# A change to a kernel

A Trainium2 kernel in raw Bass. Each change is traced through the code before it is run; then its result is given, and at the end why.

## The inputs

From the reference program:

~~~python
kernel_name = 'mk_seq_postln_d1_jaxref_r8_c61703'
_drawn_inputs = setup_inputs
def setup_inputs(seed: int=0):
    np.random.seed(seed)
    _w = jnp.asarray
    def _L0_attn_setup():
        import jax, jax.numpy as jnp
        import numpy as np
        D_MODEL = 256
        N_HEADS = 16
        HEAD_DIM = D_MODEL // N_HEADS
        ROPE_THETA = 10000.0
        BATCH = 2
        SEQ_LEN = 256
        def _apply_rope(x):
            S = x.shape[2]
            inv_freq = 1.0 / ROPE_THETA ** (jnp.arange(0, HEAD_DIM, 2, dtype=jnp.float32) / HEAD_DIM)
            t = jnp.arange(S, dtype=jnp.float32)
            freqs = jnp.outer(t, inv_freq)
            cos = jnp.cos(freqs)
            sin = jnp.sin(freqs)
            x1 = x[..., 0::2]
            x2 = x[..., 1::2]
            rot = jnp.stack([x1 * cos - x2 * sin, x1 * sin + x2 * cos], axis=-1)
            return rot.reshape(x.shape)
        key = jax.random.key(seed)
        ks = jax.random.split(key, 5)
        scale = 1.0 / np.sqrt(D_MODEL)
        x = jax.random.normal(ks[0], (BATCH, SEQ_LEN, D_MODEL), dtype=jnp.float32)
        Wq = jax.random.normal(ks[1], (D_MODEL, D_MODEL), dtype=jnp.float32) * scale
        Wk = jax.random.normal(ks[2], (D_MODEL, D_MODEL), dtype=jnp.float32) * scale
        Wv = jax.random.normal(ks[3], (D_MODEL, D_MODEL), dtype=jnp.float32) * scale
        Wo = jax.random.normal(ks[4], (D_MODEL, D_MODEL), dtype=jnp.float32) * scale
        return {'x': x, 'Wq': Wq, 'Wk': Wk, 'Wv': Wv, 'Wo': Wo}
    _L0_attn_in = _L0_attn_setup()
    def _L0_ffn_setup():
        import jax, jax.numpy as jnp
        import numpy as np
        def _sparsify_2to4(h):
            B, S, I = h.shape
            g = h.reshape(B, S, I // 4, 4)
            a = jnp.abs(g)
            _, idx = jax.lax.top_k(a, 2)
            pos = jnp.arange(4)
            mask = (pos == idx[..., 0:1]) | (pos == idx[..., 1:2])
            return (g * mask.astype(g.dtype)).reshape(B, S, I)
        key = jax.random.key(seed)
        k1, k2, k3, k4 = jax.random.split(key, 4)
        B, S, H, I = (4, 256, 256, 1024)
        x = jax.random.normal(k1, (B, S, H), dtype=jnp.float32)
        w_gate = jax.random.normal(k2, (H, I), dtype=jnp.float32) / np.sqrt(H)
        w_up = jax.random.normal(k3, (H, I), dtype=jnp.float32) / np.sqrt(H)
        w_down = jax.random.normal(k4, (I, H), dtype=jnp.float32) / np.sqrt(I)
        return {'x': x, 'w_gate': w_gate, 'w_up': w_up, 'w_down': w_down}
    _L0_ffn_in = _L0_ffn_setup()
    _d = {'L0_attn_x': _L0_attn_in['x'], 'L0_attn_Wq': _L0_attn_in['Wq'], 'L0_attn_Wk': _L0_attn_in['Wk'], 'L0_attn_Wv': _L0_attn_in['Wv'], 'L0_attn_Wo': _L0_attn_in['Wo'], 'L0_ffn_w_gate': _L0_ffn_in['w_gate'], 'L0_ffn_w_up': _L0_ffn_in['w_up'], 'L0_ffn_w_down': _L0_ffn_in['w_down']}
    _x0 = _d['L0_attn_x']
    _d['L0_attn_x'] = jax.random.normal(jax.random.fold_in(jax.random.key(seed), 1), (8, 512, 256), dtype=_x0.dtype)
    del _x0
    return _d
def setup_inputs(seed=0):
    import zlib
    import numpy as np
    out = dict(_drawn_inputs(seed))
    spreads = {}
    factors = {}
    for name, (base, spread) in spreads.items():
        noise = np.random.default_rng([zlib.crc32(name.encode()), seed]).standard_normal(out[name].shape)
        drawn = base * np.exp(spread * noise) if base else spread * noise
        out[name] = jnp.asarray(drawn.astype(out[name].dtype))
    for name, factor in factors.items():
        out[name] = (out[name] * factor).astype(out[name].dtype)
    return out
~~~

## The kernel

This version passes the check below. Parts that the changes do not touch are left out, as marked.

~~~python
import itertools
from contextlib import ExitStack
import concourse.bass as bass
from concourse import mybir
f32 = mybir.dt.float32
f32r = mybir.dt.float32r
bf16 = mybir.dt.bfloat16
ALU = mybir.AluOpType
ACT = mybir.ActivationFunctionType
AX = mybir.AxisListType
P = 128
B, S, D = 8, 512, 256
H, DH = 16, 16
I = 1024
NT = S // P
NC = D // P
HH = H // 2
EPS = 1e-5
NEG = -1e30
G4 = 4
NG = H // G4
ROWS = 64
ROWS_MAX = 3 * DH
ROWS_EXP = 3 * DH + 2
SLOTS = 20
STEPS = 20
FILLS = 20
Q3, Q02, Q1 = range(3)
FILL_KIND = [(0, Q3), (0, Q02), (1, Q3), (1, Q02), (0, Q1)]
FILL_AT = -25
WTILE = [0, 2, 1, 3]
WIN = 3
FIRST = {Q3: 9, Q02: 2, Q1: 6}
MISC = [
    ("Wo", 1, 40), ("V", 0, -18), ("V", 1, -18), ("O", 0, 23), ("V", 2, -16), ("V", 3, -16), ("O", 1, 25), ("O", 2, 25),
    ("O", 3, 27), ("QK", 0, -51), ("QK", 1, -50), ("aT", 0, 32), ("aT", 1, 32), ("QK", 2, -46), ("nm", 0, -5),
    ("QK", 3, -43), ("Wo", 0, 39),
]
V_FIRST, V_LAST = 0, 3
PV_FIRST_AT, PV_REST_AT = 3, 6
ROPE_AT = [-50, -50, -49, -48, -48, -47, -45, -42, -41, -41, -40, -40]
HIGH_AT, LOW_AT = [-47, -45, -40, -39], [-46, -44, -38, -37]
HIGH_2_AT, LOW_2_AT = [-40, -39, -37, -36], [-39, -38, -36, -35]
SPLIT_AT = [-54, -53]
QUARTER_AT = [-33, -30, -25, -20]
FIRST_FILLS = 5
PROLOGUE = [
    ("QK", 0, 0), ("QK", 0, 1), ("QK", 0, 2), ("QK", 0, 3), ("R", 0, 0), ("R", 0, 1), ("R", 0, 2), ("R", 0, 3),
    ("C", 0, 0), ("C", 0, 1), ("F", 0, 0), ("QK", 1, 0), ("R", 0, 4), ("F", 0, 1), ("R", 0, 5), ("QK", 1, 1),
    ("F", 0, 2), ("R", 0, 6), ("F", 0, 3), ("R", 0, 7), ("F", 0, 4), ("H", 1, 0), ("QK", 1, 2), ("V", 0, 0), ("V", 0, 1),
    ("F", 0, 5), ("R", 0, 8), ("F", 0, 6), ("R", 0, 9), ("H", 1, 1), ("QK", 1, 3), ("F", 0, 7),
    ("R", 0, 10), ("F", 0, 8), ("R", 0, 11), ("F", 0, 9), ("V", 0, 2), ("V", 0, 3), ("H", 1, 2),
    ("F", 0, 10), ("R", 0, 12), ("F", 0, 11), ("R", 0, 13), ("H", 1, 3), ("F", 0, 12), ("R", 0, 14),
    ("F", 0, 13), ("R", 0, 15), *[("F", 0, f) for f in range(14, FILLS)], ("QK", 2, 0), ("nm", 0, 0),
    ("F", 1, 0), ("QK", 2, 1), ("F", 1, 1), ("F", 1, 2), ("QK", 2, 2), ("F", 1, 3), ("F", 1, 4), ("QK", 2, 3),
]
LOW_1_AFTER = [4, 8, 10]
PLACE_AT = [-4, -3]
LN_AT = [47, 48]
G_FROM, G_TO = 0, SLOTS * (B - 1) + 51
WARM_UP = 40
IDLE_AT, IDLE = [-31, -30, -26, -23, -18, -16, -11, -10, -6, -4, -2, -1], 2
X_AT = [-5, -3, 5, 9]
WEIGHTS_AT, X1_AT = -28, -18
SPLIT_W_AT = [-14, -13, -12, -11, -9, -8, -7, -6, -4, -3, -2, -1, 0, 0, 1, 1]
TILE_AT = [(part, k, at) for (k, part), at in zip(itertools.product(range(8), range(2)),
                                                  [2, 4, 5, 7, 8, 9, 10, 12, 13, 14, 20, 21, 25, 27, 32, 33])]
# ... lines 68 to 74 stand in the diff
        return None
    return SLOTS * b + next(at for o, n, at in MISC if (o, n) == (op, i))
def batch_at(g, at):
    b, r = divmod(g - at, SLOTS)
    return b if r == 0 and 0 <= b < B else None
def batches_of(g, op, i, later=0):
    return [b for b in range(B) if slot_of(op, b, i) == g - later]
def part_at(g, usual, second, later=0):
    return [(b, i) for b in range(2, B) for i in range(4) if SLOTS * b + (second if b == 2 else usual)[i] == g - later]
def misc_at(g):
    return [(op, b, i) for op, i, _ in MISC for b in batches_of(g, op, i)] + [
        ("X", B - 1, i) for i, at in enumerate(X_AT) if g == SLOTS * (B - 1) + at]
def last_at(g, table):
    return [n for n, at in enumerate(table) if g == SLOTS * (B - 1) + at]
def bank_uses():
    order = [x for x in PROLOGUE if x[0] not in "FH"] + [x for g in range(G_FROM, G_TO) for x in misc_at(g)]
    return {x: (n % 3, n // 3 + 1) for n, x in enumerate(order)}
USES = bank_uses()
def wait_apart(engine, spare, semaphore, value):
    engine.wait_ge(semaphore, value)
    if not isinstance(value, int):
        engine.sem_inc(spare, 1)
class Shared:
    def __init__(self, nc, ctx):
        def sb(name, shape, dt=f32):
            return ctx.enter_context(nc.sbuf_tensor(name, shape, dt))
        def sem(name):
            return ctx.enter_context(nc.semaphore(name))
        def stack(pair):
            flat = pair[:].rearrange("p l c k q -> p (l c k q)")
            return flat.rearrange("p (hh n) -> p hh n", n=S)
        self.nc = nc
        self.v_sb0 = sb("v_sb0", [P, NT, H, 32])
        self.qk_rot = sb("qk_rot", [P, NT, 2 * D])
        self.xT_sb = sb("xT_sb", [P, NC, S])
        self.qk_raw = sb("qk_raw", [P, 2, 2 * D])
        self.ident = sb("ident", [P, P])
        self.y_sb = sb("y_sb", [P, NT, D])
        self.gate, self.up = [sb(n, [P, 2, NC, NK, P], f32r) for n in ("w_gate_parts", "w_up_parts")]
        self.q_st0, self.k_st0 = stack(self.gate), stack(self.up)
        self.q_st1, self.k_st1 = [sb(n, [P, HH, S], f32r) for n in ("q_st1", "k_st1")]
        self.xh = [sb(f"xh{i}", [P, NC, S], f32r) for i in range(2)]
        self.xl = [sb(f"xl{i}", [P, NC, S], f32r) for i in range(2)]
        self.x1h_odd = sb("x1h_odd", [P, NC, S], f32r)
        self.part_h = sb("part_h", [P, 4, S], f32r)
        self.prob13 = sb("prob13", [P, 4, S])
        self.oT_sb0 = sb("oT_sb0", [P, NG, S])
        self.cos_sin = sb("cos_sin", [P, 2, S])
        self.mx_ps = ctx.enter_context(nc.psum_tensor("mx_ps", [P, 2, S], f32))
        self.ex_ps = ctx.enter_context(nc.psum_tensor("ex_ps", [P, 2, S], f32))
        self.pv_ps = ctx.enter_context(nc.psum_tensor("pv_ps", [P, S], f32))
        self.mi_ps = [ctx.enter_context(nc.psum_tensor(f"mi_ps{i}", [P, S], f32)) for i in range(3)]
        self.x1h = [self.xh[1][:], self.x1h_odd[:]]
        self.x1l = [t[:] for t in self.xl]
        self.h = [self.v_sb0[:].rearrange("p t h c -> p t (h c)"), self.qk_rot[:]]
        self.mag = [self.part_h[:].bitcast(f32), self.prob13[:]]
        halves = self.oT_sb0[:].rearrange("p g n -> p (g n)").bitcast(bf16).rearrange("p (a k n) -> p a k n", a=2, n=S)
        self.c_x, self.c_yz = halves[:, 0], halves[:, 1]
        self.c_st = self.cos_sin[:].rearrange("p g n -> p (g n)").bitcast(bf16).rearrange("p (k n) -> p k n", n=S)
        self.x1_out = sem("x1_out")
        self.weights_in = sem("ffn_weights_in")
        self.xr_in = sem("xr_in")
        self.w_parts = sem("w_parts")
        self.xt_done = sem("xt_done")
        self.xt_h = sem("xt_h")
        self.xt_l = sem("xt_l")
        self.g_done = sem("g_done")
        self.u_done = sem("u_done")
        self.silu_s = sem("silu_s")
        self.h_s = sem("h_s")
        self.mag_s = sem("mag_s")
        self.cmp_s = sem("cmp_s")
        self.hm_hs = sem("hm_hs")
        self.hm_ls = [sem(f"hm_ls{a}") for a in range(HALVES)]
        self.x_in = sem("x_in")
        self.hm_h0, self.hm_l0 = self.q_st1, self.k_st1
    def xr(self):
        return self.xh[0][:].rearrange("p c n -> p (c n)").rearrange("p (t d) -> p t d", d=D).bitcast(f32)
    def raw_weights(self):
        gate, up = [h.rearrange("p (c n) m -> p c (n m)", c=NC) for h in (self.part_h[:].bitcast(f32), self.qk_rot[:])]
# ... lines 155 to 176 left out
    def compare(self, dve, b, a, q):
        nc, h, c_yz, cmp_s = self.nc, self.h[a], self.c_yz, self.cmp_s
        base = CMP * (HALVES * b + a)
        tok = slice(0, S)
        if q == 0:
            dve.wait_ge(self.mag_s, NK * b + 4 * a + 4)
            if not (isinstance(b, int) and b == 0 and a == 0):
                dve.wait_ge(cmp_s, base)
            self.compare_firsts(a, tok)
        elif q == 1:
            self.compare_rest(dve, a, tok, base)
        elif q == 2:
            self.count_and_keep(dve, tok, base)
        else:
            dve.wait_ge(cmp_s, base + 10)
            for r in range(2):
                nc.vector.tensor_tensor(h[:, 2 * r:2 * r + 2, :], h[:, 2 * r:2 * r + 2, :],
                                        c_yz[:, 2 * r:2 * r + 2, :], ALU.mult).then_inc(cmp_s, 1)
def attention_phase(nc, x, xT, wqkvT, woT, cos, sin, ffn_weights, q_parts, k_parts, x1, shared):
    ctx = ExitStack()
    with ctx:
# ... lines 198 to 225 left out
        ones = shared.y_sb[0:2, 0:2, :].rearrange("p t d -> p (t d)")
# ... lines 227 to 234 left out
        y_sb = shared.y_sb
# ... lines 236 to 366 left out
        def _(sp):
# ... lines 368 to 407 left out
            def load_x(b):
# ... lines 409 to 412 left out
                sp.dma_start(y_sb[:], x[b].rearrange("(t p) d -> p t d", p=P)).then_inc(x_in, 16)
            def store_x1(b):
                sp.wait_ge(ln, NT * (b + 1))
                sp.dma_start(x1[b].rearrange("(t p) d -> p t d", p=P), y_sb[:]).then_inc(x1_out, 16)
# ... lines 417 to 436 left out
            for g in range(G_FROM, G_TO):
                for b, i in part_at(g, LOW_AT, LOW_2_AT, later=1):
                    spill_part(b, i)
                for j in range(NG):
                    for b in range(2, B):
                        if g == SLOTS * b + QUARTER_AT[j]:
# ... lines 443 to 449 left out
                if g == SLOTS * (B - 1) + WEIGHTS_AT:
                    load_ffn_weights()
                if g == SLOTS * (B - 1) + X1_AT:
                    load_xr(0)
                if g == SLOTS * (B - 1) + X_AT[1] + 1:
                    load_xr(1)
        @block.gpsimd
        def _(pool):
# ... lines 458 to 530 left out
            for g in range(G_FROM, G_TO):
# ... lines 532 to 538 left out
                if 0 <= g < SLOTS * B:
                    mask(g // SLOTS, g % SLOTS)
                if (b := batch_at(g, LN_POOL_AT)) is not None and b < B - 1:
                    layer_norm(b)
                if g == SLOTS * (B - 1) + HIGH_HM_AT + 1:
                    first_low_hm()
        @block.scalar
        def _(act):
# ... lines 547 to 647 left out
            def apply_norm(b, u):
                act.wait_ge(rs, LN_PER * (b + 1))
                for t in (2 * u, 2 * u + 1):
                    nc.scalar.activation(y_sb[:, t, :], y_sb[:, t, :], ACT.Identity, bias=mrstd[:, t:t + 1],
# ... lines 652 to 700 left out
            for g in range(G_FROM, G_TO):
                if 0 <= g < SLOTS * B:
                    exp_step(g // SLOTS, g % SLOTS)
# ... lines 704 to 728 left out
                if g == SLOTS * (B - 1) + HIGH_HM_AT:
# ... lines 730 to 734 left out
        def _(dve):
# ... lines 736 to 817 left out
            def residual(b, u):
                wait_made(dve, "Wo", b, u)
                dve.wait_ge(x_in, 16 * (b + 1))
                y = y_sb[:, 2 * u:2 * u + 2, :]
                nc.vector.tensor_tensor(y, bank_of("Wo", b, u)[:].rearrange("p (t d) -> p t d", t=2), y,
                                        ALU.add).then_inc(evacuated("Wo", b, u), 1)
            def statistics(b, u):
# ... lines 825 to 827 left out
                for t in (2 * u, 2 * u + 1):
                    nc.vector.bn_stats(stats[:, t, :], y_sb[:, t, :]).then_inc(stat, 1)
# ... lines 830 to 837 left out
                part, c = divmod(j, NC)
                pair = (shared.gate, shared.up)[w]
                high, low = [pair[:, i, c, 4 * a:4 * a + 4, :] for i in range(2)]
                raw = shared.raw_weights()[w].rearrange("p c (a q j) -> p c a j q", a=HALVES, j=4)[:, c, a]
                if n == 0:
                    dve.wait_ge(shared.weights_in, 4 * 16)
                dve.wait_ge(ex_done, STEPS * (B - 2) + 5 * (j + 1))
                if part == 0:
                    last = nc.vector.tensor_copy(high, raw)
                else:
                    dve.wait_ge(shared.w_parts, n - 7)
                    last = nc.vector.tensor_tensor(low, raw, high.bitcast(f32), ALU.subtract)
                last.then_inc(shared.w_parts, 1)
            def low_x1(i):
                dve.wait_ge(shared.xt_h, i + 1)
                nc.vector.tensor_tensor(shared.x1l[i // NC][:, i % NC, :], bank_of("X", B - 1, i)[:],
                                        shared.x1h[i // NC][:, i % NC, :].bitcast(f32),
                                        ALU.subtract).then_inc(evacuated("X", B - 1, i), 1)
                dve.sem_inc(shared.xt_l, 1)
            def first_silu(k):
                dve.wait_ge(shared.silu_s, k + 1)
                if k == 0:
                    dve.wait_ge(pv_done, PV_PER * (B - 1))
                elif k == 4:
                    dve.wait_ge(shared.w_parts, 16)
                nc.vector.scalar_tensor_tensor(shared.h[k // 4][:, k % 4, :], tanh_sb[:], 1.0, tile_banks(k)[:, 0, :],
                                               ALU.add, ALU.mult).then_inc(gu_s, 1)
            def first_product(k):
                out = shared.h[k // 4][:, k % 4, :]
                dve.wait_ge(gu_s, k + 1)
                dve.wait_ge(shared.u_done, k + 1)
                nc.vector.scalar_tensor_tensor(out, out, 0.5, tile_banks(k)[:, 1, :], ALU.mult,
                                               ALU.mult).then_inc(shared.h_s, 1)
            for op, b, i in PROLOGUE:
                if op == "QK" and b == 0:
                    for k in range(3):
                        rope_op(dve, nc.vector, b, 3 * i + k)
                    if i == NT - 1:
                        for half in range(2):
                            repeat_last_heads(half)
                elif op == "R":
                    stack_replica(i)
                elif op == "F":
                    block_max(b, i)
                elif op == "nm":
                    negate_max(b)
                    low_nm(b)
            for g in range(G_FROM, G_TO):
                b, f = divmod(g - FILL_AT, SLOTS)
                if 0 <= b < B:
                    block_max(b, f)
                if (b := batch_at(g, -6)) is not None and b > 0:
                    negate_max(b)
                for b, i in part_at(g, LOW_AT, LOW_2_AT):
                    low_part(b, i)
                for b in batches_of(g, "nm", 0, later=1):
                    low_nm(b)
                for t in range(NT):
                    for b in batches_of(g, "O", t, later=1):
                        normalise(b, t)
                for c in range(NC):
                    for b in batches_of(g, "aT", c, later=1):
                        low_aT(b, c)
                for u in range(2):
                    for b in batches_of(g, "Wo", u, later=1):
                        if b < B - 1:
                            residual(b, u)
                            statistics(b, u)
                if (b := batch_at(g, 42)) is not None and b < B - 1:
                    mean_and_variance(b)
                for n in last_at(g, SPLIT_W_AT):
                    split_ffn_weight(n)
                for i in last_at(g - 1, X_AT):
                    low_x1(i)
                for n in last_at(g - 1, [at for _, _, at in TILE_AT]):
                    part, k, _ = TILE_AT[n]
                    (first_silu, first_product)[part](k)
                for q in last_at(g, COMPARE_AT):
                    if q == 0:
                        for t in range(NT):
# ... lines 918 to 925 stand in the diff
                bank, use = USES[op, b, i]
                if use > 1:
                    pe.wait_ge(mi_ev[bank], use - 1)
                return mi_ps[bank]
            def three_terms(out, lh, ll, rh, rl):
                terms = [(a, r, c) for c in range(NC) for a, r in ((lh, rh), (lh, rl), (ll, rh))]
                for n, (a, r, c) in enumerate(terms):
                    last = nc.tensor.matmul(out, a(c), r(c), start=n == 0, stop=n == len(terms) - 1)
                return last
            def project_qk(b, t):
                out = start_bank("QK", b, t)
                if t == 0:
                    pe.wait_ge(x_split, 2 * (b + 1))
                    if b == 0:
                        pe.wait_ge(w_low, 1)
                tok, par = slice(P * t, P * t + P), b % 2
                if b == 0:
                    three_terms(out[:], lambda c: xh[par][:, c, tok], lambda c: xl[par][:, c, tok],
                                lambda c: wqkv_h[:, c, 0:2 * D], lambda c: wqkv_l[:, c, 0:2 * D]).then_inc(
                                    made("QK", b, t), 1)
                else:
                    a, odd = divmod(t, 2)
                    features = slice(D * a + odd, D * a + D, 2)
                    three_terms(out[:], lambda c: wqkv_h[:, c, features], lambda c: wqkv_l[:, c, features],
                                lambda c: xh[par][:, c, :], lambda c: xl[par][:, c, :]).then_inc(made("QK", b, t), 1)
            def project_v(b, t):
                out = start_bank("V", b, t)
                if b == 0 and t == V_FIRST:
                    pe.wait_ge(w_low, 2)
                tok, par = slice(P * t, P * t + P), b % 2
                three_terms(out[:, 0:D], lambda c: xh[par][:, c, tok], lambda c: xl[par][:, c, tok],
                            lambda c: wqkv_h[:, c, 2 * D:], lambda c: wqkv_l[:, c, 2 * D:]).then_inc(
                                made("V", b, t), 1)
            def transpose_table(i):
                out = start_bank("C", 0, i)
                pe.wait_ge(tables, i + 1)
                for t in range(NT):
                    last = nc.tensor.transpose(out[:, P * t:P * t + P],
                                               table_rows[:, i, t].rearrange("p h i -> p (h i)"), ident[:])
                last.then_inc(made("C", 0, i), 1)
            def replicate(i):
                hh, a = divmod(i, 2)
                out = start_bank("R", 0, i)
                if i == 0:
                    pe.wait_ge(fourfold_s, NT - 1)
                    pe.wait_ge(fourfold_d, 1)
                elif i == HH:
                    pe.wait_ge(fourfold_d, 2)
                at = P * (HH * a + hh)
                for t in range(NT):
                    last = nc.tensor.transpose(out[:, P * t:P * t + P], fourfold[t][:, at:at + P], ident[:])
                last.then_inc(made("R", 0, i), 1)
            def transpose_maxima(b):
                out = start_bank("nm", b, 0)
                pe.wait_ge(nm, b + 1)
                for w, t in enumerate(WTILE):
                    last = nc.tensor.transpose(out[0:H, P * t:P * t + P], nmax[:, :, w], ident[:])
                last.then_inc(made("nm", b, 0), 1)
            def output_heads(b, t):
                out = start_bank("O", b, t)
                if t == 0:
                    pe.wait_ge(oT_ev, NG * (b + 1))
                for j in range(NG):
                    last = nc.tensor.transpose(out[:, P * j:P * j + P], oT_sb[b % 2][:, j, P * t:P * t + P], ident[:])
                last.then_inc(made("O", b, t), 1)
            def output_transposes(b, c):
                out = start_bank("aT", b, c)
                if c == 0:
                    for t in range(NT):
                        wait_evacuated(pe, "O", b, t)
                for t in range(NT):
                    last = nc.tensor.transpose(out[:, P * t:P * t + P], attn[:, t, P * c:P * c + P], ident[:])
                last.then_inc(made("aT", b, c), 1)
            def output_product(b, u):
                out = start_bank("Wo", b, u)
                if u == 0:
                    for c in range(NC):
                        wait_evacuated(pe, "aT", b, c)
                    if b == 0:
                        pe.wait_ge(w_low, 3)
# ... lines 1006 to 1158 left out
            for g in range(G_FROM, G_TO):
                b, f = divmod(g - FILL_AT, SLOTS)
# ... lines 1161 to 1163 left out
                if 0 <= g < SLOTS * B:
                    score_step(g // SLOTS, g % SLOTS)
# ... lines 1166 to 1183 left out
DOWN_AFTER = {5: (0,), 6: (1,), 7: (2, 3)}
XT_AFTER = {1: 0, 5: 1}
def ffn_phase(nc, x1, out, shared):
    ctx = ExitStack()
    with ctx:
# ... lines 1189 to 1201 left out
        y_sb = [shared.xT_sb[:].rearrange("p c (t d) -> p (c t) d", d=D), shared.y_sb[:]]
# ... lines 1203 to 1240 left out
        def down_bank(b, t):
            if isinstance(b, int) and b == B - 1:
# ... lines 1243 to 1246 left out
        def _(sp):
# ... lines 1248 to 1250 left out
            def load_y(b, par):
                sp.dma_start(y_sb[par], x1[b].rearrange("(t p) d -> p t d", p=P)).then_inc(y_in, 16)
            def iteration(b, par, X=True, Dn=True):
                if Dn and not (isinstance(b, int) and b == B - 1):
# ... lines 1255 to 1258 left out
                if Dn:
                    if isinstance(b, int) and b == B - 1:
# ... lines 1261 to 1264 left out
                    sp.dma_start(out[b].rearrange("(t p) d -> p t d", p=P), y_sb[par]).then_inc(y_out, 16)
# ... lines 1266 to 1270 left out
            sp.dma_start(x1[B - 1].rearrange("(t p) d -> p t d", p=P), shared.y_sb[:]).then_inc(shared.x1_out, 16)
# ... lines 1272 to 1277 left out
                iteration(b, b % 2, X=False)
        @block.gpsimd
        def _(pool):
            nc.gpsimd.memset(mhalf[:], -0.5).then_inc(const_s, 1)
            pool.wait_ge(const_s, 1)
            def low_hm(b, par):
                pool.wait_ge(hm_hs, HIGHS * b + 2)
                nc.gpsimd.tensor_tensor(hm_l[par][:, 0:4, :], h[0][:], hm_h[par][:, 0:4, :].bitcast(f32),
                                        ALU.subtract).then_inc(hm_ls[0], 1)
            def deviation(b, par):
                wait_apart(pool, spare_pool, mv, NT * (b + 1))
                nc.gpsimd.tensor_scalar(vare[:], meanvar[par][:, :, 1], EPS, None, ALU.add).then_inc(rs, 1)
                wait_apart(pool, spare_pool, rs, LN_STEPS * b + 1)
                nc.gpsimd.tensor_tensor(rstd[par][:], vare[:], mhalf[:], ALU.pow).then_inc(rs, 1)
                wait_apart(pool, spare_pool, rs, LN_STEPS * b + 2)
                nc.gpsimd.tensor_tensor(mrstd[par][:], meanvar[par][:, :, 0], rstd[par][:], ALU.mult).then_inc(rs, 1)
                wait_apart(pool, spare_pool, rs, LN_STEPS * b + 3)
                nc.gpsimd.tensor_scalar(mrstd[par][:], mrstd[par][:], -1.0, None, ALU.mult).then_inc(rs, 1)
            pool.wait_ge(x1_mv, NT)
            nc.gpsimd.tensor_scalar(vare[:], meanvar[1][:, :, 1], EPS, None, ALU.add).then_inc(x1_rs, 1)
            pool.wait_ge(x1_rs, 1)
            nc.gpsimd.tensor_tensor(rstd[1][:], vare[:], mhalf[:], ALU.pow).then_inc(x1_rs, 1)
            pool.wait_ge(x1_rs, 2)
            nc.gpsimd.tensor_tensor(mrstd[1][:], meanvar[1][:, :, 0], rstd[1][:], ALU.mult).then_inc(x1_rs, 1)
            pool.wait_ge(x1_rs, 3)
            nc.gpsimd.tensor_scalar(mrstd[1][:], mrstd[1][:], -1.0, None, ALU.mult).then_inc(x1_rs, 1)
            with pool.Fori(0, 3) as i:
                low_hm(2 * i + 1, 1)
                deviation(2 * i, 0)
                low_hm(2 * i + 2, 0)
                deviation(2 * i + 1, 1)
            low_hm(7, 1)
            deviation(6, 0)
            deviation(7, 1)
        @block.scalar
        def _(act):
            raw = shared.raw_weights()
            def high_down(a):
                nc.scalar.activation(wd_h[:, 4 * a:4 * a + 4, :].rearrange("p k d -> p (k d)"), raw[2 + a],
                                     ACT.Copy).then_inc(w_high, 1)
            def high_x(b, c, par):
                act.wait_ge(xt_done, NC * b + c + 1)
                nc.scalar.activation(xh[par][:, c, :], x_ps[:], ACT.Copy).then_inc(xt_h, 1)
            def silu(b, k):
                act.wait_ge(g_done, NK * b + k + 1)
                if not (isinstance(b, int) and b == 0 and k < 2):
                    act.wait_ge(h_s, NK * b + k - 1)
                nc.scalar.activation(g_sb[:, k % 2, :], g_ps[k % 2], ACT.Silu).then_inc(silu_s, 1)
            def magnitude(b, k):
                a = k // 4
                act.wait_ge(h_s, NK * b + k + 1)
                if k % 4 == 0 and not (isinstance(b, int) and b == 0):
                    act.wait_ge(cmp_s, CMP * (HALVES * (b - 1) + a) + 3)
                nc.scalar.activation(mag[a][:, k % 4, :], h[a][:, k % 4, :], ACT.Abs).then_inc(mag_s, 1)
            def high_hm(b, a, par):
                for r in range(2):
                    act.wait_ge(cmp_s, CMP * (HALVES * b + a) + 11 + r)
                    nc.scalar.activation(hm_h[par][:, 4 * a + 2 * r:4 * a + 2 * r + 2, :], h[a][:, 2 * r:2 * r + 2, :],
                                         ACT.Copy).then_inc(hm_hs, 1)
            def last_high_hm(b, par):
                for u in range(2):
                    tok = slice(D * u, D * u + D)
                    act.wait_ge(cmp_s, CMP * (HALVES * b + 1) + LAST_CMP * (u + 1))
                    nc.scalar.activation(hm_h[par][:, 4:NK, tok], h[1][:, :, tok], ACT.Copy).then_inc(hm_hs, 1)
            def apply_norm(b, par, tiles=range(NT)):
                act.wait_ge(rs, LN_STEPS * (b + 1))
                for t in tiles:
                    nc.scalar.activation(y_sb[par][:, t, :], y_sb[par][:, t, :], ACT.Identity, bias=mrstd[par][:, t:t + 1],
                                         scale=rstd[par][:, t:t + 1]).then_inc(ln, 1)
            def apply_last_norm():
                y = shared.y_sb
                act.wait_ge(x1_rs, 4)
                for t in range(NT):
                    nc.scalar.activation(y[:, t, :], y[:, t, :], ACT.Identity, bias=mrstd[1][:, t:t + 1],
                                         scale=rstd[1][:, t:t + 1]).then_inc(x1_ln, 1)
            def iteration(b, par, G=True, X=True, Dn=True, norm=True):
                if G:
                    for k in range(NK):
                        silu(b + 1, k)
                        if k > 0:
# ... lines 1358 to 1365 stand in the diff
                            high_x(b + 2, XT_AFTER[k], par)
                        if k == 3 and Dn:
                            high_hm(b, 1, par)
# ... lines 1369 to 1374 stand in the diff
            iteration(0, 0, norm=False)
            with act.Fori(0, 2) as i:
                iteration(2 * i + 1, 1)
                iteration(2 * i + 2, 0)
            iteration(5, 1)
            iteration(6, 0, X=False)
            iteration(7, 1, G=False, X=False)
            apply_norm(7, 1, range(0, NT, 2))
        @block.vector
        def _(dve):
            raw = shared.raw_weights()
            def last_residual():
                y = shared.y_sb
                dve.wait_ge(shared.x_in, 16 * B)
                for u in range(2):
# ... lines 1390 to 1395 stand in the diff
                for t in range(NT):
                    dve.wait_ge(x1_stat, t + 1)
                    nc.vector.bn_aggr(meanvar[1][:, t, :], stats[:, t, :]).then_inc(x1_mv, 1)
            def low_down(a):
                dve.wait_ge(w_high, 1 + a)
                nc.vector.tensor_tensor(wd_l[:, 4 * a:4 * a + 4, :].rearrange("p k d -> p (k d)"), raw[2 + a],
                                        wd_h[:, 4 * a:4 * a + 4, :].rearrange("p k d -> p (k d)").bitcast(f32),
                                        ALU.subtract).then_inc(w_low, 1)
            def low_x(b, c, par):
                dve.wait_ge(xt_h, NC * b + c + 1)
                nc.vector.tensor_tensor(xl[par][:, c, :], x_ps[:], xh[par][:, c, :].bitcast(f32),
                                        ALU.subtract).then_inc(xt_l, 1)
            def product(b, k):
                dve.wait_ge(silu_s, NK * b + k + 1)
                dve.wait_ge(u_done, NK * b + k + 1)
                if k % 4 == 0 and not (isinstance(b, int) and b == 0):
# ... lines 1412 to 1418 stand in the diff
                    dve.wait_ge(mag_s, NK * (b + 1))
# ... lines 1420 to 1425 stand in the diff
            def last_low_hm(b, par, u):
                tok = slice(D * u, D * u + D)
                dve.wait_ge(hm_hs, HIGHS * b + 3 + u)
                nc.vector.tensor_tensor(hm_l[par][:, 4:NK, tok], h[1][:, :, tok],
                                        hm_h[par][:, 4:NK, tok].bitcast(f32), ALU.subtract).then_inc(hm_ls[1], 1)
            def low_hm(b, par):
                for r in range(2):
                    k = 4 + 2 * r
                    dve.wait_ge(hm_hs, HIGHS * b + 3 + r)
                    nc.vector.tensor_tensor(hm_l[par][:, k:k + 2, :], h[1][:, 2 * r:2 * r + 2, :],
                                            hm_h[par][:, k:k + 2, :].bitcast(f32), ALU.subtract).then_inc(hm_ls[1], 1)
            def residual(b, t, par):
                dve.wait_ge(d_done, NT * b + t + 1)
                if t == 0:
                    dve.wait_ge(y_in, 16 * (b + 1))
                nc.vector.tensor_tensor(y_sb[par][:, t, :], down_bank(b, t)[:, 0:D], y_sb[par][:, t, :], ALU.add).then_inc(res, 1)
            def statistics(b, t, par):
                dve.wait_ge(res, NT * b + t + 1)
                nc.vector.bn_stats(stats[:, t, :], y_sb[par][:, t, :]).then_inc(stat, 1)
            def mean_and_variance(b, par):
                for n in range(NT):
                    wait_apart(dve, spare_dve, stat, NT * b + n + 1)
                    nc.vector.bn_aggr(meanvar[par][:, n, :], stats[:, n, :]).then_inc(mv, 1)
            def residual_and_statistics(b, t, par):
                residual(b, t, par)
                if t:
                    statistics(b, t - 1, par)
                if t == NT - 1:
                    statistics(b, t, par)
                    mean_and_variance(b, par)
            def last_apply_norm(b, par, t):
                dve.wait_ge(rs, LN_STEPS * b + 2)
                nc.vector.tensor_scalar(y_sb[par][:, t, :], y_sb[par][:, t, :], meanvar[par][:, t, 0:1],
                                        rstd[par][:, t:t + 1], ALU.subtract, ALU.mult).then_inc(ln_dve, 1)
            def iteration(b, par, G=True, X=True, Dn=True):
                if G:
                    for k in range(NK):
                        if k == 4 and Dn:
                            low_hm(b, par)
# ... lines 1465 to 1492 stand in the diff
                iteration(2 * i + 2, 0)
            iteration(5, 1)
            iteration(6, 0, X=False)
            iteration(7, 1, G=False, X=False)
        @block.tensor
        def _(pe):
            def project(b, k, par):
                first = isinstance(b, int) and b == 0 and k < 2
                if k == 0:
                    pe.wait_ge(xt_l, NC * (b + 1))
                for dst, wh, wl, read, inc in ((g_ps, wg_h, wg_l, silu_s, g_done), (u_ps, wu_h, wu_l, h_s, u_done)):
                    if not first:
                        pe.wait_ge(read, NK * b + k - 1)
                    n = 0
                    for c in range(NC):
                        for w, xx in ((wh, xh), (wh, xl), (wl, xh)):
                            last = nc.tensor.matmul(dst[k % 2], w[:, c, k, :], xx[par][:, c, :],
                                                    start=n == 0, stop=n == 3 * NC - 1)
                            n += 1
                    last.then_inc(inc, 1)
            def down_last(b, par):
                def terms(tiles, ks, pairs, first=False, last=False):
                    for t in tiles:
                        tok = slice(P * t, P * t + P)
                        todo = [(hm, w, k) for k in ks for hm, w in pairs]
                        for n, (hm, w, k) in enumerate(todo):
                            product = nc.tensor.matmul(down_bank(b, t)[:, 0:D], hm[par][:, k, tok], w[:, k, :],
                                                       start=first and n == 0, stop=last and n == len(todo) - 1)
                        if last:
                            product.then_inc(d_done, 1)
                high = ((hm_h, wd_h), (hm_h, wd_l))
                low = ((hm_l, wd_h),)
                pe.wait_ge(h_s, NK * (b + 1))
                pe.wait_ge(hm_hs, HIGHS * b + 2)
                terms(range(NT), range(4), high, first=True)
                pe.wait_ge(hm_ls[0], b + 1)
                terms(range(NT), range(4), low)
                for u in range(2):
                    tiles = (2 * u, 2 * u + 1)
                    pe.wait_ge(hm_hs, HIGHS * b + 3 + u)
                    terms(tiles, range(4, NK), high)
                    pe.wait_ge(hm_ls[1], 2 * b + 1 + u)
                    terms(tiles, range(4, NK), low, last=True)
            def down(b, t, par):
                if t == 0:
                    pe.wait_ge(x1_res, 2)
                    pe.wait_ge(w_low, 2)
                    for a in range(HALVES):
                        pe.wait_ge(hm_ls[a], (1 + a) * (b + 1))
                if t >= 2:
                    pe.wait_ge(res, NT * b + t - 1)
                tok = slice(P * t, P * t + P)
                n = 0
                for k in range(NK):
                    for hm, w in ((hm_h, wd_h), (hm_h, wd_l), (hm_l, wd_h)):
                        last = nc.tensor.matmul(d_ps[t % 2][:, 0:D], hm[par][:, k, tok], w[:, k, :],
                                                start=n == 0, stop=n == 3 * NK - 1)
                        n += 1
                last.then_inc(d_done, 1)
            def transpose_x(b, c):
                if c == 0:
                    pe.wait_ge(xr_in, 16 * (b + 1))
                pe.wait_ge(xt_l, NC * b + c)
                for t in range(NT):
                    last = nc.tensor.transpose(x_ps[:, P * t:P * t + P], xr[:, t, P * c:P * c + P], ident[:])
                last.then_inc(xt_done, 1)
            def iteration(b, par, G=True, X=True, Dn=True):
                if G:
                    for k in range(NK):
                        project(b + 1, k, 1 - par)
                        if X and k in XT_AFTER:
                            transpose_x(b + 2, XT_AFTER[k])
                        if Dn and k in DOWN_AFTER:
                            for t in DOWN_AFTER[k]:
                                down(b, t, par)
                else:
                    down_last(b, par)
            with pe.Fori(0, 3) as i:
                iteration(2 * i, 0)
                iteration(2 * i + 1, 1)
# ... lines 1573 to 1581 left out
        shared = Shared(nc, ctx)
# ... lines 1583 to 1612 left out
~~~

## The check

Each version is built for the chip and then run in the instruction-level simulator with its race detector on. The run must end, and the outputs must be finite and agree with the reference within bounds. A version can fail by a data race, a semaphore race, a deadlock, NaN or inf, wrong values, a read of memory that it has not written, or a refusal by the build. The simulator fills memory that was never written with NaN and refuses most reads of bytes that still belong to an earlier tile.

## Change 1, to the kernel above

~~~diff
--- before.py
+++ after.py
@@ -68,7 +68,6 @@
 LATE = 5
 MAGNITUDE_AT = [6, 9, 11, 14, 34, 34, 35, 35]
 COMPARE_AT = [15, 16, 17, 18]
-SECOND_COMPARE_AT = 37
 LN_POOL_AT, HIGH_HM_AT = 44, 20
 def slot_of(op, b, i):
     if (op, b, i) in PROLOGUE:
@@ -918,8 +917,6 @@
                             wait_made(dve, "O", B - 2, t)
                         dve.wait_ge(rope, 3 * NT * B)
                     shared.compare(dve, 0, 0, q)
-                if g == SLOTS * (B - 1) + SECOND_COMPARE_AT:
-                    shared.compare(dve, 0, 1, 0)
         @block.tensor
         def _(pe):
             def start_bank(op, b, i):
@@ -1358,8 +1355,6 @@
                             magnitude(b + 1, k - 1)
                         if not norm and k in (1, 2):
                             high_down(k - 1)
-                        if not norm and k == 6:
-                            apply_last_norm()
                         if norm and k == 2:
                             apply_norm(b - 1, 1 - par)
                         if X and k in XT_AFTER:
@@ -1369,6 +1364,8 @@
                         if k == 7:
                             magnitude(b + 1, 7)
                             high_hm(b + 1, 0, 1 - par)
+                            if not norm:
+                                apply_last_norm()
                 else:
                     last_high_hm(b, par)
                     apply_norm(b - 1, 1 - par)
@@ -1390,6 +1387,8 @@
                     half = y[:, 2 * u:2 * u + 2, :]
                     nc.vector.tensor_tensor(half, last_wo[u][:].rearrange("p (t d) -> p t d", t=2), half,
                                             ALU.add).then_inc(x1_res, 1)
+            def last_statistics():
+                y = shared.y_sb
                 for t in range(NT):
                     dve.wait_ge(x1_res, t // 2 + 1)
                     nc.vector.bn_stats(stats[:, t, :], y[:, t, :]).then_inc(x1_stat, 1)
@@ -1412,7 +1411,7 @@
                     dve.wait_ge(hm_ls[k // 4], (1 + k // 4) * b)
                 nc.vector.tensor_tensor(h[k // 4][:, k % 4, :], u_ps[k % 2], g_sb[:, k % 2, :],
                                         ALU.mult).then_inc(h_s, 1)
-            def last_compare(b, u):
+            def last_compare(b, u, between):
                 base = CMP * (HALVES * b + 1) + LAST_CMP * u
                 tok = slice(D * u, D * u + D)
                 if u == 0:
@@ -1420,6 +1419,7 @@
                 dve.wait_ge(cmp_s, base)
                 shared.compare_firsts(1, tok)
                 shared.compare_rest(dve, 1, tok, base)
+                between()
                 shared.count_and_keep(dve, tok, base)
                 dve.wait_ge(cmp_s, base + 10)
                 nc.vector.tensor_tensor(h[1][:, :, tok], h[1][:, :, tok], shared.c_yz[:, :, tok], ALU.mult).then_inc(cmp_s, 1)
@@ -1465,28 +1465,32 @@
                         product(b + 1, k)
                         if isinstance(b, int) and b == 0 and k in (1, 2):
                             low_down(k - 1)
-                        if isinstance(b, int) and b == 0 and k == 3:
+                        if isinstance(b, int) and b == 0 and k == 4:
                             last_residual()
+                        if isinstance(b, int) and b == 0 and k == 6:
+                            last_statistics()
                         if X and k in XT_AFTER:
                             low_x(b + 2, XT_AFTER[k], par)
                         if k < 3 and Dn:
                             shared.compare(dve, b, 1, k + 1)
                         if k >= 4:
                             shared.compare(dve, b + 1, 0, k - 4)
-                        if Dn and k in DOWN_AFTER:
+                        if Dn and k in DOWN_AFTER and not (k == 7 and isinstance(b, int) and b + 1 == B - 1):
                             for t in DOWN_AFTER[k]:
                                 residual_and_statistics(b, t, par)
                     if not (isinstance(b, int) and b + 1 == B - 1):
                         shared.compare(dve, b + 1, 1, 0)
                 else:
-                    last_compare(b, 0)
-                    last_compare(b, 1)
-                    for u in range(2):
-                        last_low_hm(b, par, u)
+                    last_compare(b, 0, lambda: None)
+                    last_compare(b, 1, lambda: last_low_hm(b, par, 0))
+                    for t in DOWN_AFTER[7]:
+                        residual_and_statistics(b - 1, t, 1 - par)
+                    last_low_hm(b, par, 1)
                     for t in range(NT):
                         residual_and_statistics(b, t, par)
                     for t in range(1, NT, 2):
                         last_apply_norm(b, par, t)
+            shared.compare(dve, 0, 1, 0)
             iteration(0, 0)
             with dve.Fori(0, 2) as i:
                 iteration(2 * i + 1, 1)
~~~

### Trace

1. Hunks in order.
 - `SECOND_COMPARE_AT` goes, and `shared.compare(dve, 0, 1, 0)` leaves the attention vector loop (semaphores `mag_s`, `cmp_s`; buffers `prob13`, `c_x`).
 - Scalar FFN block: `apply_last_norm()` moves from k == 6 to after `high_hm` at k == 7 (`x1_rs`, `x1_ln`, `y_sb`).
 - `last_residual` is split; its bn_stats/bn_aggr half becomes `last_statistics` (`x1_stat`, `x1_mv`, `stats`, `meanvar[1]`).
 - `last_compare` takes a `between` callback.
 - Vector iteration: `last_residual` moves from k == 3 to k == 4 and statistics to k == 6. Tiles 2 and 3 of batch 6 move into iteration 7, and `last_low_hm(…, 0)` moves inside the second `last_compare`. The removed compare is issued just before `iteration(0, 0)`.

2. Does the moved compare meet its waits? With b=0, a=1, q=0 it waits `mag_s` ≥ 4·1+4 = 8 and `cmp_s` ≥ CMP. `MAGNITUDE_AT` has eight entries, the last at 35, and all four quarters of compare(0,0) are issued at 15..18, so both values come from the attention phase. Its results are first needed in `iteration(0, 0)` at k=0 by `shared.compare(dve, b, 1, k + 1)`, which follows on the same queue. The operands `mag[1]` = `prob13`, `c_x` and `h` belong to `Shared`, so no phase-local allocation replaces them. The first overwriter of `mag[1]`, `magnitude(1, 4)`, waits `cmp_s` ≥ CMP·(0+1)+3, which is three increments into the compare of batch 0, half 1, that this one starts; `magnitude(1, 5)` to `magnitude(1, 7)` follow it on the same queue. The order holds.

3. Can `mag_s` be satisfied by the wrong increment? ScalarE could reach `magnitude(1, 0)` and raise it to 9 before the vector queue looks. The Trainium skill states that the ScalarE queue is strict FIFO, and one engine makes all these increments, so 9 still implies the eight needed ones.

4. `last_residual` at k == 4: does PE overwrite its banks or deadlock? `down(0, 0)` comes after `project(1, 5)` and waits `x1_res` ≥ 2. Projection 5 needs `silu_s` ≥ 12 and `h_s` ≥ 12, products up to (1,3), all issued before `last_residual`. The vector queue reaches it after `product(1, 4)`, which needs PE's projection 4, silu 4 and the two `hm_ls[1]` increments of `low_hm(0)`. `low_hm(0)` at k == 4 needs `high_hm(0, 1)`, issued by ScalarE at k == 3. There is no cycle. `transpose_x(2, 0)` at k=1 already ran ahead of the old residual at k=3 without an `x1_res` wait, so `x_ps` was not ordered by that point either.

5. `last_statistics` at k == 6 shares `stats` with ordinary statistics. At k=5 the vector queue issues `residual_and_statistics(0, 0, 0)`, and for t=0 this is only a residual. At k=6 the order is product(1,6), last_statistics (four bn_stats, four bn_aggr, each waiting `x1_stat` ≥ t+1), then `shared.compare(dve, 1, 0, 2)`, then residual(0,1), then `statistics(0, 0)` writing `stats[:, 0]`. So the reads of `stats` are issued before the first overwrite. Between them `shared.compare(dve, 1, 0, 2)` waits for `cmp_s` increments of vector instructions issued after `last_statistics`; VectorE is strict FIFO, so those increments cover its reads of `stats`. One slot later would have collided; this one does not.

6. Pool and the moved norm. Pool starts with `pool.wait_ge(x1_mv, NT)`, then `x1_rs` 1..4, and only then `low_hm(1, 1)`, which waits for `high_hm(1, 0)`. ScalarE now does `magnitude(1, 7)`, `high_hm(1, 0)`, then waits `x1_rs` ≥ 4. `x1_mv` reaches 4 at vector k=6, earlier than `product(1, 7)`, so nothing waits backwards. `compare(1, 1, 0)` at the end of vector iteration 0 needs `mag_s` ≥ 16, made before the norm.

7. Does anything the vector engine needs before product(1,7) sit behind `x1_ln`? The SP stores `x1[B - 1]` after the norm, and its wait and the first `load_y` are among left-out lines. `residual(0, 0)` at vector k=5 waits `y_in` ≥ 16. If that load followed the store on SP, the later norm would close a cycle. The load targets `y_sb[0]` = `xT_sb` and batch 0, independent of the store, but its place cannot be seen. The transposes at k=1 wait `xr_in` ≥ 48, and the load behind that wait already could not follow the old norm at k=6. No printed line makes the cycle.

8. `rstd[1]`, `mrstd[1]`: next written by `deviation(1, 1)` after `mv` ≥ 8. Those vector steps follow products of batch 2, which wait `silu_s` increments issued by ScalarE after the norm. `load_y(1, 1)` into `shared.y_sb` has its guard in a left-out line; the load is first needed in iteration 1.

9. Tail, iteration(6, 0): k=5 and k=6 still run tiles 0 and 1, giving `res` = 25, 26. PE `down(6, 2)` waits 25 and `down(6, 3)` waits 26, so PE advances to `down_last(7)`. Does `down_last` overwrite `d_ps` before tiles 2 and 3 are read? It waits `h_s` ≥ 64 and `hm_hs` ≥ HIGHS·7+2. Both could already be met in the old version before `residual(6, 2)`, because compare(7,0,3) preceded it in k=7. Therefore `down_bank(7, t)` could not rely on those residuals; the four accumulations open at once also need four separate banks, and `h_s` = 64 is the release of the four gate and up banks. The exact assignment is left out.

10. Iteration 7. `last_compare(7, 0)` ends with the `cmp_s` increment that gives LAST_CMP; ScalarE's u=0 copy waits for it and increments `hm_hs` to HIGHS·7+3. The callback waits that value, so it cannot stall on later vector work. It writes only tokens 0..255 of `hm_l[1]`, while `count_and_keep` handles tokens 256..511. It increments `hm_ls[1]` to 15, and the later call gives 16. PE waits 2·7+1+u = 15, 16, in agreement.

11. The deferred residuals then give `res` 27, 28 and `stat` up to 28, then `mv` 28, before batch 7's counts. ScalarE reaches `apply_norm(6, 0)` after `last_high_hm`, whose u=1 copy needs only `last_compare(7, 1)`. `last_low_hm(7, 1)` needs that same copy. Pool `deviation(6, 0)` follows, then `ln` and SP's store. Batch 7's first stats write follows batch 6's bn_aggr. The skip condition fires only for the integer b = 6, so no tile is lost or doubled.

12. Every printed dependency holds. The riskiest access is the `stats` reuse at k=6, closed by the `cmp_s` wait in step 5; the residual doubt is the left-out SP order in step 7. A pass is the forecast.

Verdict before the run: it passes the check (chance of passing: 85 in 100).

### Result

The version passed the check. It also gave the right result on a Trainium2 chip.

## Why change 1 passed

A near version deadlocked:

~~~text
DeadlockException: Deadlock detected!
simulate(): machine quiescent with 31 timeline(s) still parked — deadlock:
  core 0 I-7309: parked on SemWait { wait: SyncWait { sync_type: semaphore, id: 183, ant_name: Some("f_ln"), wait_mode: sem_ge_imm, wait_value: Some(28), wait_reg: None }, receive_overhead_ns: 0 }
  core 0 I-7391: parked on SemWait { wait: SyncWait { sync_type: semaphore, id: 181, ant_name: Some("f_mv"), wait_mode: sem_ge_imm, wait_value: Some(28), wait_reg: None }, receive_overhead_ns: 35 }
[cut]
~~~

From that version to this one:

~~~diff
--- before.py
+++ after.py
@@ -1484,10 +1484,8 @@
                     last_compare(b, 0, lambda: None)
                     last_compare(b, 1, lambda: last_low_hm(b, par, 0))
-                    last_low_hm(b, par, 1)
-                    for t in range(2):
-                        residual_and_statistics(b, t, par)
                     for t in DOWN_AFTER[7]:
                         residual_and_statistics(b - 1, t, 1 - par)
-                    for t in (2, 3):
+                    last_low_hm(b, par, 1)
+                    for t in range(NT):
                         residual_and_statistics(b, t, par)
                     for t in range(1, NT, 2):
~~~

The fragile place is the moved tail of batch 6. `res`, `stat` and `mv` are plain counters, so a wait on `NT * b + t + 1` works only if tiles are issued in batch order. This rule comes from the code.

In `iteration(6, 0)` tiles 0 and 1 bring `res` to 26. The passing version next runs `for t in DOWN_AFTER[7]:` with `residual_and_statistics(b - 1, t, 1 - par)`, which gives 27 and 28. `statistics(6, 3)` finds its 28, and `mean_and_variance(6, 0)` brings `mv` to 28. Only then does batch 7 start at 29.

The near version put tiles 0 and 1 of batch 7 first. If the queue got through their residuals, `res` would be 28, while `statistics(7, 0)` waits for 29. The increments still missing come from later instructions on the same vector queue, so it can never go on. An earlier stall on `y_in` is possible, but SP's order is left out.

Either way batch 6's aggregates stay behind it. That matches the message: `f_mv` parked at 28, Pool's `deviation(6, 0)`, and `f_ln` at 28, batch 6's norm count and likely SP's store wait. The cut message does not show the vector engine's own wait.

The trace in hindsight. The forecast was right. Step 11 decided it: "The deferred residuals then give `res` 27, 28 and `stat` up to 28, then `mv` 28, before batch 7's counts." That is the order the near version lacked. Step 9 gave its starting value, 26.

One sentence of step 3 is false, without effect on the verdict: `magnitude(1, 0)` waits for `h_s` ≥ 9, and the ninth increment is `product(1, 0)`, which follows the moved compare on the vector queue. So ScalarE cannot raise `mag_s` to 9 before that compare's wait is met, and the eight needed increments are the only ones it can see.

Step 12 ranked the `stats` reuse as riskiest and passed over the counter order that the near version broke.

Step 7 rested on left-out SP lines and step 9 on the left-out bank assignment. The pass settles both for this simulated run: the later norm closes no cycle, and `down_last(7)` takes no bank that the deferred residuals still need. The chip run gave the right result as well.

To carry over. When per-tile work of one batch is moved past another batch's on the same engine, recount each shared counter in the new issue order. Check that no wait needs an increment that comes later on its own queue.
